# A change to a kernel

A Trainium2 kernel in raw Bass. Each change is traced through the code before it is run; then its result is given, and at the end why.

## The inputs

From the reference program:

~~~python
kernel_name = 'mk_adaln_d1_jaxref_r8_70c74a'
_drawn_inputs = setup_inputs
def setup_inputs(seed: int=0):
    np.random.seed(seed)
    _w = jnp.asarray
    def _L0_attn_setup():
        import math
        import jax, jax.numpy as jnp
        import numpy as np
        HEADS = 16
        key = jax.random.key(seed)
        k1, k2, k3, k4, k5 = jax.random.split(key, 5)
        B, S, D = (2, 256, 128)
        return {'x': jax.random.normal(k1, (B, S, D), dtype=jnp.float32), 'Wqkv': jax.random.normal(k2, (3 * D, D), dtype=jnp.float32) * (1.0 / math.sqrt(D)), 'bqkv': jax.random.normal(k3, (3 * D,), dtype=jnp.float32) * 0.02, 'Wo': jax.random.normal(k4, (D, D), dtype=jnp.float32) * (1.0 / math.sqrt(D)), 'bo': jax.random.normal(k5, (D,), dtype=jnp.float32) * 0.02}
    _L0_attn_in = _L0_attn_setup()
    def _L0_ffn_setup():
        import jax, jax.numpy as jnp
        import numpy as np
        K_TOP = 2
        key = jax.random.key(seed)
        k1, k2, k3 = jax.random.split(key, 3)
        B, S, H, E = (4, 256, 128, 8)
        hidden_states = jax.random.normal(k1, (B, S, H), dtype=jnp.float32)
        router_w = jax.random.normal(k2, (E, H), dtype=jnp.float32) * 0.02
        expert_weights = jax.random.normal(k3, (E, H, H), dtype=jnp.float32) * 0.02
        return {'hidden_states': hidden_states, 'router_w': router_w, 'expert_weights': expert_weights}
    _L0_ffn_in = _L0_ffn_setup()
    _L0_c = _w((lambda *s: np.random.randn(*s).astype(np.float32) * 0.05)(4, 128))
    _L0_wmod = _w((lambda *s: np.random.randn(*s).astype(np.float32) * 0.05)(128, 6 * 128) * 128 ** (-0.5))
    _d = {'L0_attn_x': _L0_attn_in['x'], 'L0_attn_Wqkv': _L0_attn_in['Wqkv'], 'L0_attn_bqkv': _L0_attn_in['bqkv'], 'L0_attn_Wo': _L0_attn_in['Wo'], 'L0_attn_bo': _L0_attn_in['bo'], 'L0_ffn_router_w': _L0_ffn_in['router_w'], 'L0_ffn_expert_weights': _L0_ffn_in['expert_weights'], 'L0_c': _L0_c, 'L0_wmod': _L0_wmod}
    _x0 = _d['L0_attn_x']
    _d['L0_attn_x'] = jax.random.normal(jax.random.fold_in(jax.random.key(seed), 1), (4, 1024, 128), dtype=_x0.dtype)
    del _x0
    return _d
def setup_inputs(seed=0):
    import zlib
    import numpy as np
    out = dict(_drawn_inputs(seed))
    spreads = {}
    factors = {'L0_attn_bqkv': 26.499, 'L0_attn_bo': 8.0}
    for name, (base, spread) in spreads.items():
        noise = np.random.default_rng([zlib.crc32(name.encode()), seed]).standard_normal(out[name].shape)
        drawn = base * np.exp(spread * noise) if base else spread * noise
        out[name] = jnp.asarray(drawn.astype(out[name].dtype))
    for name, factor in factors.items():
        out[name] = (out[name] * factor).astype(out[name].dtype)
    return out
~~~

## The kernel

This version passes the check below. Parts that the changes do not touch are left out, as marked.

~~~python
from contextlib import ExitStack
import concourse.bass as bass
from concourse import mybir
ALU = mybir.AluOpType
ACT = mybir.ActivationFunctionType
AX = mybir.AxisListType
F32 = mybir.dt.float32
F32R = mybir.dt.float32r
U32 = mybir.dt.uint32
I32 = mybir.dt.int32
P = 128
HEADS = 16
# ... lines 13 to 19 left out
def reached(eng, sem, count):
    if not isinstance(count, int) or count > 0:
        eng.wait_ge(sem, count)
# ... lines 23 to 27 left out
def spread(ap, axis, n):
    ap = ap.unsqueeze(axis)
    shape = list(ap.shape)
    shape[axis] = n
    return ap.broadcast_to(shape)
def adaln_block(nc, x, Wqkv, bqkv, Wo, bo, router_w, expert_w, c, wmod, out):
    B, S, D = x.shape
    hd = D // HEADS
    J = HEADS
    R = S // HEADS
    G = P // R
    T = B * S // P
    TB = S // P
    NE = router_w.shape[0]
    TOK = R * J
    KT = TOK // P
    HALF = TOK // 2
    JH = J // 2
# ... lines 46 to 48 left out
    PIECES = ((0, 2), (2, 4), (4, 6), (6, 8))
# ... lines 50 to 55 left out
    with ExitStack() as ctx:
        def sb(name, shape, dt=F32):
            return ctx.enter_context(nc.sbuf_tensor(name, shape, dt))
        def sem(name):
            return ctx.enter_context(nc.semaphore(name))
        x_all = sb("x_all", [P, T, D])
        out_all = sb("out_all", [P, T, D])
        ident = sb("ident", [P, P])
# ... lines 64 to 118 left out
        attn = sb("attn", [P, 8, R])
# ... lines 120 to 122 left out
        valsT = sb("valsT", [P, P])
# ... lines 124 to 126 left out
        moments2 = sb("moments2", [P, 2])
        var_eps2 = sb("var_eps2", [P, 1])
        rstd2 = sb("rstd2", [P, 1])
# ... lines 130 to 136 left out
        router_p = sb("router_p", [P, NE])
# ... lines 138 to 143 left out
        pair_w = sb("pair_w", [P, 2])
        pair_pw = sb("pair_pw", [P, 2])
        bias_w = sb("bias_w", [P, 1])
        coef0 = sb("coef0", [P, NE])
        coef1 = sb("coef1", [P, NE])
        coef = sb("coef", [P, NE])
        weighted = sb("weighted", [P, 2, NE, D])
# ... lines 151 to 159 stand in the diff
        ps_side = ctx.enter_context(nc.psum_tensor("ps_side", [P, 512], F32))
        x_first, x_early, x_rest, c_loaded, wmod_loaded, w_loaded, bqkv_loaded, small_loaded, experts_loaded = (
# ... lines 162 to 168 stand in the diff
        dve_consts = sem("dve_consts")
        setup_dve, setup_pe, setup_act, bv_ready = sem("setup_dve"), sem("setup_pe"), sem("setup_act"), sem("bv_ready")
        experts_are_gated = sem("experts_are_gated")
        names = """
            stats1_done moments1_done var1_done rstd1_done xhat_done xhatT_done hT_done qk_ps_done v_ps_done
            qkT_done qk_hi_done qk_parts_done values_done
            squares_done norms_done norm_max_done normT_done norm_top_done bounded_done
            attn_saved sums_inv_done valsT_done attn_proj_done x_gated_done x1_done
            stats2_done moments2_done var2_done rstd2_done x1hat_done x1hatT_done h2T_done logits_done
# ... lines 178 to 184 stand in the diff
        probs_ready = [[sem(f"probs_ready_{k}_{g}") for g in range(G)] for k in range(KT)]
        pv_done = [sem(f"pv_done_{k}") for k in range(KT)]
        experts_done = [sem(f"experts_done_{n}") for n in range(4)]
        weighted_done = [sem(f"weighted_done_{n}") for n in range(4)]
        M_PE, M_DVE = G * KT + 1, G * KT + 3 + 2 * G
        m_scores, m_taken = sem("m_scores"), sem("m_taken")
        def tiles(eng, tile):
# ... lines 192 to 199 left out
        def slot(k, g):
            return 2 if g == 0 else k % 2
        def plus(eng, t, n):
            return t + n if isinstance(t, int) else eng.snap(t + n)
        def times(eng, t, n):
            return t * n if isinstance(t, int) else eng.to_reg(t * n)
        def batch_of(eng, t):
# ... lines 207 to 215 stand in the diff
            reached(eng, q_loaded, loaded_before)
            for h in range(2):
                rows = qk_parts[h * R:(h + 1) * R, 0].bitcast(F32).rearrange("p a (g r) -> p a g r", g=G)
                for place, a in enumerate((0, 1, 0)):
                    if 3 * h + place not in copies:
                        continue
                    eng.dma_start(q_scr[h, :, place].rearrange("g p r -> p g r"), rows[:, a]).then_inc(q_written, 16)
        def read_q(eng, n1, parity, stacks=range(4)):
            q_count, scores_before = times(eng, n1, 96), times(eng, plus(eng, n1, -2), 1)
            reached(eng, scores_ready[KT - 1][G - 1], scores_before)
            reached(eng, q_written, q_count)
            for g in range(G):
# ... lines 228 to 234 left out
        def store(eng, y1, y):
# ... lines 236 to 238 left out
            if isinstance(y, int):
                eng.dma_start(dst, src).then_inc(out_stored, 16)
            else:
                eng.dma_start(dst.rearrange("t p d -> p t d"), src).then_inc(out_stored, 16)
        def write_attn(eng, w1, rows):
            loaded_before = times(eng, plus(eng, w1, -1), 32)
            reached(eng, ev["attn_saved"], w1)
            reached(eng, a_loaded, loaded_before)
            for n in rows:
                g, h, q = n // 2, n % 2, 32 * n
                eng.dma_start(a_scr[8 * h:8 * h + 8, :, g, :].rearrange("j m r -> m j r"), attn[q:q + hd + 1]).then_inc(a_written, 16)
        block = ctx.enter_context(nc.Block())
        @block.sync
        def _(sp):
            sp.dma_start(c_in[:], c).then_inc(c_loaded, 16)
            sp.dma_start(wmod_in[:, 0:2 * D], wmod[:, 0:2 * D]).then_inc(wmod_loaded, 16)
            sp.dma_start(x_all[:, 0:1, :], x_tiles[:, 0:1, :]).then_inc(x_first, 16)
            sp.dma_start(wqkv_in[:], Wqkv.rearrange("(k p) i -> p k i", p=P)).then_inc(w_loaded, 16)
            bias_parts = bqkv.rearrange("(h i c d o) -> c h d i o", h=2, c=3, d=hd, o=1)
            for h in range(2):
                sp.dma_start(bqk_cols[h * R:(h + 1) * R, 0:1], bias_parts[0, h], allow_slow_non_contiguous=True).then_inc(bias_cols_loaded, 16)
            sp.dma_start(bqk_cols[:, 1:2], bqkv.rearrange("(j c d o) -> c d j o", c=3, d=hd, o=1)[1],
                         allow_slow_non_contiguous=True).then_inc(bias_cols_loaded, 16)
            sp.dma_start(bqkv_rows[:], bqkv.partition_broadcast(P)).then_inc(bqkv_loaded, 16)
            sp.dma_start(x_all[:, 1:4, :], x_tiles[:, 1:4, :]).then_inc(x_early, 16)
            sp.dma_start(wmod_in[:, 2 * D:6 * D], wmod[:, 2 * D:6 * D]).then_inc(wmod_loaded, 16)
            sp.dma_start(wo_in[:], Wo).then_inc(small_loaded, 16)
            sp.dma_start(router_in[:], router_w).then_inc(small_loaded, 16)
            sp.dma_start(bo_rows[:], bo.partition_broadcast(P)).then_inc(small_loaded, 16)
            def write_k(n1):
# ... lines 269 to 272 left out
                for g in range(G):
                    sp.dma_start(k_scr[g].rearrange("a p r -> p a r"), src[:, :, g * R:(g + 1) * R]).then_inc(k_written, 16)
            def read_k(n1, parity):
# ... lines 276 to 278 left out
                for g in range(G):
                    rows = k_scr[g].rearrange("a (d j) r -> (a d) (j r)", d=hd)
                    for h in range(2):
                        p0 = 64 * g + 32 * h
                        sp.dma_start(key_stack[p0:p0 + 32, parity].bitcast(F32).rearrange("p j r -> p (j r)"),
                                     spread(rows, 1, 2)).then_inc(k_loaded, 16)
            def prologue():
# ... lines 286 to 289 left out
                sp.dma_start(experts_in[:], expert_w.rearrange("e h o -> h e o")).then_inc(experts_loaded, 16)
# ... lines 291 to 293 left out
            def read_attn(w1):
                vals_before = times(sp, plus(sp, w1, -1), 1)
                written = times(sp, w1, 64)
                reached(sp, a_written, written)
                reached(sp, ev["valsT_done"], vals_before)
                rows = a_scr.rearrange("j m g r -> j m (g r)")
                sp.dma_start(sums[:], rows[:, hd:hd + 1].broadcast_to([J, hd, P])).then_inc(a_loaded, 16)
                sp.dma_start(attnT[:], rows[:, 0:hd]).then_inc(a_loaded, 16)
            def tile(t, parity, before, after):
                if before:
                    read_attn(t)
                if after >= 2:
                    n1 = plus(sp, t, 3)
                    write_k(n1)
                    write_q(sp, n1)
                    read_k(n1, parity)
                    read_q(sp, n1, parity)
# ... lines 311 to 318 stand in the diff
        @block.gpsimd
        def _(pool):
            g = nc.gpsimd
            g.memset(ident[:], 0.0).then_inc(ident0, 1)
            pool.wait_ge(ident0, 1)
            g.affine_select(out=ident[:], in_=ident[:], compare_op=ALU.not_equal, fill=1.0, base=0,
                            pattern=[[-1, P]], channel_multiplier=1).then_inc(ident_ready, 1)
            for e in range(NE):
# ... lines 327 to 330 left out
            def rstd(u1, stats, var_eps, out_, done_in, done_var, done_out):
                reached_apart(pool, ev[done_in], u1, x_rest, 16)
                g.tensor_scalar(var_eps[:], stats[:, 1:2], EPS, 1.0, ALU.add, ALU.mult).then_inc(ev[done_var], 1)
                reached(pool, ev[done_var], u1)
                g.tensor_tensor(out_[:], var_eps[:], minus_half[:], ALU.pow).then_inc(ev[done_out], 1)
            def squares_of_tile(u1):
                reached(pool, ev["qkT_done"], u1)
                flat, src = squares[:].rearrange("p c t -> p (c t)"), qkT[:].rearrange("p c t -> p (c t)")
                g.tensor_tensor(flat, src, src, ALU.mult).then_inc(ev["squares_done"], 1)
# ... lines 340 to 344 left out
            def gated_x(y, y1):
# ... lines 346 to 352 left out
                g.tensor_tensor(dst, src, bias, ALU.add).then_inc(ev["x_gated_done"], 1)
            def router_tail(y1):
                reached_apart(pool, ev["pair_w_done"], y1, x_rest, 16)
                g.tensor_scalar(coef0[:], expert_ids[:], top_idf[:, 0:1], pair_w[:, 0:1], ALU.is_equal, ALU.mult)\
                    .then_inc(ev["coef0_done"], 1)
                g.tensor_scalar(coef1[:], expert_ids[:], top_idf[:, 1:2], pair_w[:, 1:2], ALU.is_equal, ALU.mult)\
                    .then_inc(ev["coef1_done"], 1)
            def router_coef(y1):
# ... lines 361 to 364 left out
                g.tensor_tensor(coef[:], coef0[:], coef1[:], ALU.add).then_inc(ev["coef_done"], 1)
            def mix_eight(y1, ring):
                reached(pool, weighted_done[2], y1)
                reached(pool, weighted_done[3], y1)
                g.tensor_tensor(mix4[:], weighted[:, ring, 0:4, :], weighted[:, ring, 4:8, :], ALU.add).then_inc(ev["mix4_done"], 1)
                reached(pool, ev["mix4_done"], y1)
                g.tensor_tensor(mix2[:], mix4[:, 0:2, :], mix4[:, 2:4, :], ALU.add).then_inc(ev["mix2_done"], 1)
            def mix_two(y, y1, ring):
                reached(pool, ev["mix2_done"], y1)
                g.tensor_tensor(mixed[:], mix2[:, 0, :], mix2[:, 1, :], ALU.add).then_inc(ev["mixed_done"], 1)
                reached(pool, ev["mixed_done"], y1)
                reached(pool, ev["base_done"], y1)
                if isinstance(y, int):
                    g.tensor_tensor(out_all[:, y, :], base[:, ring, :], mixed[:], ALU.add).then_inc(ev["out_done"], 1)
                else:
                    g.tensor_tensor(out_all[:, bass.ds(y, 1), :], base[:, ring:ring + 1, :],
                                    mixed[:].rearrange("p (a d) -> p a d", a=1), ALU.add).then_inc(ev["out_done"], 1)
            def tile(t, parity, before, after, past=0):
# ... lines 383 to 395 left out
                if past < 4 <= before:
                    mix_two(plus(pool, t, -4), plus(pool, t, -3), parity)
# ... lines 398 to 401 left out
            rstd(1, moments1, var_eps1, rstd1, "moments1_done", "var1_done", "rstd1_done")
            squares_of_tile(1)
            for n1 in (2, 3):
                rstd(n1, moments1, var_eps1, rstd1, "moments1_done", "var1_done", "rstd1_done")
            squares_of_tile(2)
            tiles(pool, body)
            router_tail(T - 2)
# ... lines 409 to 423 stand in the diff
            nc.scalar.activation(c_exp[:], cT[:], ACT.Exp, scale=-1.0).then_inc(setup_act, 1)
            def router(y1):
                reached(act, ev["logits0_done"], y1)
                nc.scalar.activation(router_exp[:], logits0[:], ACT.Exp).then_inc(ev["router_exp_done"], 1)
            def tile(t, parity, before, after):
                t1 = plus(act, t, 1)
                for k in range(KT):
                    for g in range(G):
                        reached(act, scores_ready[k][g], t1)
                        reached(act, pv_done[(k - RING) % KT], t if k < RING else t1)
                        nc.scalar.activation(probs[:, k % RING, g, :], ps_scores[:, slot(k, g), :], ACT.Exp, scale=SCALE)\
                            .then_inc(probs_ready[k][g], 1)
                        if before and 5 <= k * G + g < 9:
                            write_attn(act, t, (k * G + g - 5,))
                        if after == 0 and k == KT - 1 and g == 0:
                            router(t - 1)
                    if k == 0 and before >= 3:
                        router(plus(act, t, -2))
                    if k == 3 and before == 0:
                        read_q(act, 2, 1)
                if before == 4:
                    store(act, plus(act, t, -3), plus(act, t, -4))
# ... lines 446 to 479 stand in the diff
        @block.tensor
        def _(pe):
            def keep_warm(n, dst=ps_scores[:, 0, 0:P]):
                for _ in range(n):
                    nc.tensor.matmul(dst, ident[:], ident[:], start=True, stop=True)
            def modulation(chunk):
                return nc.tensor.matmul(ps_attn[:, chunk * B:(chunk + 1) * B], wmod_in[:, chunk * D:(chunk + 1) * D],
                                        siluT[:], start=True, stop=True)
            def setup_first():
                pe.wait_ge(ident_ready, 1)
                keep_warm(2)
                pe.wait_ge(c_loaded, 16)
                nc.tensor.transpose(ps_attn[:, 0:B], c_in[:], ident[0:B, 0:B]).then_inc(setup_pe, 1)
                keep_warm(2)
                pe.wait_ge(w_loaded, 16)
                for k in range(3):
                    mm = nc.tensor.transpose(ps_scores[:, 2, k * P:(k + 1) * P], wqkv_in[:, k, :], ident[:])
                mm.then_inc(setup_pe, 1)
# ... lines 498 to 502 left out
            def setup_columns():
# ... lines 504 to 509 left out
                nc.tensor.transpose(ps_attn[:, 2 * P:3 * P], wo_in[:], ident[:]).then_inc(setup_pe, 1)
            def setup_gates(k):
                pe.wait_ge(setup_dve, SETUP_COLUMNS)
                for b in range(B):
                    mm = nc.tensor.matmul(ps_side[:, b * D:(b + 1) * D], gate_cols[:, k * B + b:k * B + b + 1].broadcast_to([P, P]),
                                          ident[:], start=True, stop=True)
                mm.then_inc(setup_pe, 1)
            def a_transpose(z1):
                reached(pe, ev["xhat_done"], z1)
                nc.tensor.transpose(ps_side[:, 0:P], xhat[:], ident[:]).then_inc(ev["xhatT_done"], 1)
            def a_project_qk(n1, ring):
                reached(pe, ev["hT_done"], n1)
                for c in range(2):
                    mm = nc.tensor.matmul(ps_side[:, c * P:(c + 1) * P], wqkT[:, c, :], hT[:, ring, :], start=True, stop=True)
                mm.then_inc(ev["qk_ps_done"], 1)
            def a_project_v(u1, ring, col):
                for n in range(G):
                    for odd in range(2):
                        mm = nc.tensor.matmul(ps_side[odd * R:(odd + 1) * R, col + n * R:col + (n + 1) * R],
                                              hT[:, ring, n * R:(n + 1) * R], wvT[:, odd].rearrange("p k d -> p (k d)"),
                                              start=True, stop=True)
                mm.then_inc(ev["v_ps_done"], 1)
            def a_norms(ps, n1):
                reached(pe, ev["squares_done"], n1)
                for n in range(2):
                    mm = nc.tensor.matmul(ps[:, n * J:(n + 1) * J], squares[:, n, :], head_sum[:, n, :], start=True, stop=True)
                mm.then_inc(ev["norms_done"], 1)
            def a_normT(ps, u1):
                reached(pe, ev["norm_max_done"], u1)
                nc.tensor.matmul(ps, norm_max[:].broadcast_to([P, P]), ident_r[:], start=True, stop=True).then_inc(ev["normT_done"], 1)
            def exact_maxima(t, parity):
# ... lines 541 to 543 left out
                for n in range(G * KT):
# ... lines 545 to 548 left out
                    for hh in range(2):
                        mm = nc.tensor.matmul(ps_scores[:, n % 2, hh * HALF:(hh + 1) * HALF],
# ... lines 551 to 553 left out
                    mm.then_inc(m_scores, 1)
                reached(pe, m_taken, taken0 + (1 + G * KT + 3))
                for g in range(G):
                    for k in range(KT):
                        p0 = 64 * g + 32 * (k // 4)
                        mm = nc.tensor.matmul(ps_scores[p0:p0 + 2, g, (k % 4) * P:(k % 4 + 1) * P],
                                              max_parts[:, g * KT + k, :], ident[:], start=True, stop=True,
                                              tile_position=(0, p0))
                mm.then_inc(m_scores, 1)
                reached(pe, m_taken, taken0 + (1 + M_DVE))
            def scores(t, t1, parity, k, exact):
# ... lines 565 to 568 left out
                for g in range(G):
                    for h in range(2):
                        p0 = 64 * g + 32 * h
                        out_ = ps_scores[:, slot(k, g), h * HALF:(h + 1) * HALF]
                        mm = nc.tensor.matmul(out_, key_stack[p0:p0 + 32, parity, 2 * k:2 * k + 2, :].rearrange("p j r -> p (j r)"),
                                              query_stack[p0:p0 + 32, parity, :, :].rearrange("p i r -> p (i r)"),
                                              start=True, stop=not exact, tile_position=(p0, 0))
                        if exact:
                            mm = nc.tensor.matmul(out_, ones[p0:p0 + 2, :], max_rows[p0:p0 + 2, :],
                                                  start=False, stop=True, tile_position=(p0, 0))
                    if exact or h == 1:
                        mm.then_inc(scores_ready[k][g], 1)
            def weigh(t, t1, parity, k):
                if k == 0:
                    reached(pe, ev["attn_saved"], t)
                    reached(pe, ev["values_done"], t1)
                for g in range(G):
                    reached(pe, probs_ready[k][g], t1)
                    for h in range(2):
                        q = 32 * (2 * g + h)
                        mm = nc.tensor.matmul(ps_attn[q:q + 32, :], values[:, parity, g, k, :],
                                              probs[:, k % RING, g, h * HALF:(h + 1) * HALF],
                                              start=(k == 0), stop=(k == KT - 1), tile_position=(0, q))
                mm.then_inc(pv_done[k], 1)
            def c_project(ps, y1, b):
                reached_apart(pe, ev["valsT_done"], y1, setup_dve, SETUP_ALL)
                rhs = wo_gated[:, b, :] if isinstance(b, int) else wo_gated[:, bass.ds(b, 1), :].rearrange("p a d -> p (a d)")
                nc.tensor.matmul(ps[:, 0:P], valsT[:], rhs, start=True, stop=True).then_inc(ev["attn_proj_done"], 1)
            def c_transpose(ps, y1):
                reached(pe, ev["x1hat_done"], y1)
                nc.tensor.transpose(ps[:, 0:P], x1hat[:], ident[:]).then_inc(ev["x1hatT_done"], 1)
            def c_logits(ps, y1, ring):
                reached(pe, ev["h2T_done"], y1)
                nc.tensor.matmul(ps[:, P:P + NE], h2T[:, ring, :], routerT[:], start=True, stop=True)\
                    .then_inc(ev["logits_done"], 1)
            def c_experts(ps, y, b, ring, piece):
                e0, e1 = PIECES[piece]
                if piece == 0:
                    pe.wait_ge(experts_are_gated, min(y + 1, B) if isinstance(y, int) else B)
                if isinstance(b, int):
                    rhs = experts_gated[:, b, e0:e1, :].rearrange("p e d -> p (e d)")
                else:
                    rhs = experts_gated[:, bass.ds(b, 1), e0:e1, :].rearrange("p a e d -> p (a e d)")
                nc.tensor.matmul(ps[:, 4 * P - (e1 - e0) * D:4 * P], h2T[:, ring, :], rhs, start=True, stop=True)\
                    .then_inc(experts_done[piece], 1)
# ... lines 614 to 687 left out
            def tile(t, parity, before, after):
# ... lines 689 to 701 left out
                for k in range(0, KT, 2):
# ... lines 703 to 710 left out
                    if k == 4:
# ... lines 712 to 714 left out
                        side2(ps_side, at, batch, parity, before, after, 0)
                    if k == 6:
                        drained2(at, before, after, 0)
                        side3(ps_side, at, batch, parity, before, after, 0)
                    with pe.If(flag == 0):
                        between_sides(at, parity, before, k + 1, True)
                    with pe.Else():
                        between_sides(at, parity, before, k + 1, False)
            def finish():
# ... lines 724 to 763 stand in the diff
            a_project_qk(1, 0)
            a_project_v(1, 0, 2 * P)
            setup_columns()
            reached(pe, ev["qkT_done"], 1)
            reached(pe, ev["values_done"], 1)
            pe.wait_ge(dve_consts, 2)
            a_norms(ps_scores[:, 1, 0:2 * J], 1)
            a_normT(ps_scores[:, 1, HALF:HALF + P], 1)
# ... lines 772 to 775 left out
            a_norms(ps_side[:, P + NE:P + NE + 2 * J], 2)
# ... lines 777 to 779 left out
        def _(dve):
# ... lines 781 to 794 left out
            def a_xhat(z, z1):
# ... lines 796 to 799 left out
                v.tensor_scalar(dst, src, moments1[:, 0:1], rstd1[:], ALU.subtract, ALU.mult).then_inc(ev["xhat_done"], 1)
# ... lines 801 to 807 left out
            def a_qk(n1):
                reached(dve, ev["qk_ps_done"], n1)
                v.tensor_tensor(qkT[:], ps_side[:, 0:2 * P].rearrange("p (c t) -> p c t", c=2), spread(bqk_cols[:], 2, P),
                                ALU.add).then_inc(ev["qkT_done"], 1)
# ... lines 812 to 825 left out
            def a_norm_max(ps, n1):
                reached(dve, ev["norms_done"], n1)
                v.tensor_reduce(norm_max[:], ps, AX.X, ALU.max).then_inc(ev["norm_max_done"], 1)
# ... lines 829 to 834 left out
            def exact_maxima(t, t1, parity):
                reached_apart(dve, ev["bounded_done"], t1, x_first, 16)
                is_bounded = dve.value_load(bounded_int[0:1, parity, :], min_val=0, max_val=1)
                with dve.If(is_bounded == 0):
                    scores0, taken0 = plus(dve, t, 0) * M_PE, plus(dve, t, 0) * M_DVE
                    for n in range(G * KT):
                        reached(dve, m_scores, scores0 + (n + 1))
                        v.tensor_reduce(row_max[:, n:n + 1], ps_scores[:, n % 2, :], AX.X, ALU.max).then_inc(m_taken, 1)
                    reached(dve, m_taken, taken0 + (1 + G * KT))
                    v.tensor_scalar(max_neg[:], row_max[:], -1.0, None, ALU.mult)
                    v.tensor_scalar(max_hi[:], row_max[:], -1.0, None, ALU.mult).then_inc(m_taken, 1)
# ... lines 846 to 849 left out
                    for g in range(G):
                        for h in range(2):
                            rows = slice(64 * g + 32 * h, 64 * g + 32 * h + 2)
                            v.tensor_copy(max_rows[rows, :], ps_scores[rows, g, 0:HALF]).then_inc(m_taken, 1)
                with dve.Else():
                    dve.sem_inc(m_taken, M_DVE)
            def c_save(y1):
# ... lines 857 to 859 left out
                v.tensor_copy(attn[:].rearrange("p j r -> p (j r)"), ps_attn[:]).then_inc(ev["attn_saved"], 1)
            def c_vals(y1):
                loaded = times(dve, y1, 32)
                reached(dve, a_loaded, loaded)
                v.reciprocal(sums_inv[:], sums[:]).then_inc(ev["sums_inv_done"], 1)
                reached(dve, ev["sums_inv_done"], y1)
                v.tensor_tensor(valsT[:], attnT[:], sums_inv[:], ALU.mult).then_inc(ev["valsT_done"], 1)
            def c_x1(ps, y1, ring):
                reached(dve, ev["attn_proj_done"], y1)
                reached(dve, ev["x_gated_done"], y1)
                v.tensor_tensor(x1[:, ring, :], ps[:, 0:P], x_gated[:], ALU.add).then_inc(ev["x1_done"], 1)
                reached(dve, ev["x1_done"], y1)
                v.bn_stats(stats2[:], x1[:, ring, :]).then_inc(ev["stats2_done"], 1)
                reached_apart(dve, ev["stats2_done"], y1, x_rest, 16)
                v.bn_aggr(moments2[:], stats2[:]).then_inc(ev["moments2_done"], 1)
            def c_x1hat(y1, ring):
                reached(dve, ev["rstd2_done"], y1)
                reached(dve, ev["moments2_done"], y1)
                v.tensor_scalar(x1hat[:], x1[:, ring, :], moments2[:, 0:1], rstd2[:], ALU.subtract, ALU.mult)\
                    .then_inc(ev["x1hat_done"], 1)
            def c_h2T(ps, y, y1, ring):
                experts_before = plus(dve, y1, -2)
                reached(dve, ev["x1hatT_done"], y1)
                reached(dve, experts_done[3], experts_before)
                v.tensor_scalar(h2T[:, ring, :], ps[:, 0:P], mod_col(y, 3), mod_col(y, 2), ALU.mult, ALU.add)\
                    .then_inc(ev["h2T_done"], 1)
            def c_logits(ps, y1):
                logits = ps[:, P:P + NE]
                reached_apart(dve, ev["logits_done"], y1, x_rest, 16)
                v.max(top_logits[:], logits).then_inc(ev["top_logits_done"], 1)
                reached(dve, ev["top_logits_done"], y1)
                v.tensor_scalar(logits0[:], logits, top_logits[:, 0:1], None, ALU.subtract).then_inc(ev["logits0_done"], 1)
            def c_router_top(y1):
# ... lines 893 to 908 left out
                v.tensor_scalar(pair_eps[:], pair_sum[:], TOP_EPS, None, ALU.add).then_inc(ev["pair_eps_done"], 1)
            def c_router_weights(y1):
                reached(dve, ev["pair_eps_done"], y1)
                v.reciprocal(pair_inv[:], pair_eps[:]).then_inc(ev["pair_inv_done"], 1)
                reached(dve, ev["pair_inv_done"], y1)
                reached(dve, ev["top_idf_done"], y1)
                v.tensor_scalar(pair_w[:], top_p[:, 0:2], pair_inv[:], None, ALU.mult).then_inc(ev["pair_w_done"], 1)
            def c_router_base(y, y1, ring):
                reached(dve, ev["pair_w_done"], y1)
                v.tensor_tensor(pair_pw[:], top_p[:, 0:2], pair_w[:], ALU.mult).then_inc(ev["pair_pw_done"], 1)
                reached(dve, ev["pair_pw_done"], y1)
                v.tensor_tensor(bias_w[:], pair_pw[:, 0:1], pair_pw[:, 1:2], ALU.add).then_inc(ev["bias_w_done"], 1)
# ... lines 921 to 925 left out
                v.scalar_tensor_tensor(out=base[:, ring, :], in0=gate, scalar=bias_w[:], in1=x1[:, ring, :], op0=ALU.mult,
                                       op1=ALU.add).then_inc(ev["base_done"], 1)
            def c_weigh(ps, y1, ring, piece):
                e0, e1 = PIECES[piece]
                mix_before = plus(dve, y1, -2)
                reached(dve, experts_done[piece], y1)
                if piece == 0:
                    reached(dve, ev["coef_done"], y1)
                    reached(dve, ev["mix4_done"], mix_before)
                v.tensor_tensor(weighted[:, ring, e0:e1, :],
                                ps[:, 4 * P - (e1 - e0) * D:4 * P].rearrange("p (e d) -> p e d", d=D),
                                spread(coef[:, e0:e1], 2, D), ALU.mult).then_inc(weighted_done[piece], 1)
# ... lines 938 to 969 left out
            def tile(banks, t, parity, before, after, past):
# ... lines 971 to 1015 left out
                if after >= 0 and before:
                    c_vals(t)
                written3(at, before, after, past)
                if after >= 2:
                    a_norm_max(banks[3][:, P + NE:P + NE + 2 * J], at[3])
                if after >= 3:
                    a_hT(at[3], at[4], 1 - parity)
                if past < 2 <= before:
                    c_logits(banks[3], at[-1])
                if past < 3 <= before:
                    c_weigh(banks[3], at[-2], 1 - parity, 1)
                if after == 0:
# ... lines 1028 to 1079 stand in the diff
                return v.tensor_scalar(dst, src, float(k % 2), None, ALU.add)
            def prologue():
                a_hT(0, 1, 0)
                dve.wait_ge(bias_cols_loaded, 16 * 3)
                reached(dve, ev["v_ps_done"], 1)
                a_qk(1)
                a_qk_parts(0, 1)
# ... lines 1087 to 1089 left out
                a_norm_max(ps_scores[:, 1, 0:2 * J], 1)
# ... lines 1091 to 1102 left out
            def head_sums():
# ... lines 1104 to 1106 left out
                v.tensor_reduce(head_rows[:, 1], ident[:].rearrange("p (d j) -> p j d", d=hd), AX.X, ALU.add).then_inc(dve_consts, 1)
# ... lines 1108 to 1180 left out
~~~

## The check

Each version is built for the chip and then run in the instruction-level simulator with its race detector on. The run must end, and the outputs must be finite and agree with the reference within bounds. A version can fail by a data race, a semaphore race, a deadlock, NaN or inf, wrong values, a read of memory that it has not written, or a refusal by the build. The simulator fills memory that was never written with NaN and refuses most reads of bytes that still belong to an earlier tile.

## Change 1, to the kernel above

~~~diff
--- before.py
+++ after.py
@@ -151,9 +151,9 @@
         mix4 = sb("mix4", [P, 4, D])
         mix2 = sb("mix2", [P, 2, D])
         mixed = sb("mixed", [P, D])
-        tail_pairs = sb("tail_pairs", [P, 2, 2, D])
-        tail_four = sb("tail_four", [P, 2, D])
-        tail_sum = sb("tail_sum", [P, D])
+        coef_last = sb("coef_last", [P, NE])
+        last_inv = sb("last_inv", [R, 2 * G, JH])
+        last_rows = sb("last_rows", [R, 2 * G, JH, hd])
         base = sb("base", [P, 2, D])
         ps_scores = ctx.enter_context(nc.psum_tensor("ps_scores", [P, SLOTS, TOK], F32))
         ps_attn = ctx.enter_context(nc.psum_tensor("ps_attn", [P, 512], F32))
@@ -162,7 +162,7 @@
             sem("x_first"), sem("x_early"), sem("x_rest"), sem("c_loaded"), sem("wmod_loaded"), sem("w_loaded"), sem("bqkv_loaded"),
             sem("small_loaded"), sem("experts_loaded"))
         bias_cols_loaded = sem("bias_cols_loaded")
-        out_stored, out_last = sem("out_stored"), sem("out_last")
+        out_stored = sem("out_stored")
         k_written, q_written, k_loaded, q_loaded = sem("k_written"), sem("q_written"), sem("k_loaded"), sem("q_loaded")
         a_written, a_loaded = sem("a_written"), sem("a_loaded")
         ident0, ident_ready, pool_consts = sem("ident0"), sem("ident_ready"), sem("pool_consts")
@@ -178,7 +178,7 @@
             top_logits_done logits0_done router_exp_done router_sum_done router_inv_done router_p_done top_p_done top_id_done
             top_idf_done pair_sum_done pair_eps_done pair_inv_done pair_w_done pair_pw_done bias_w_done
             coef0_done coef1_done coef_done
-            tail_mix_done base_done mix4_done mix2_done mixed_done out_done
+            attn_half_saved last_rowsT_done last_inv_done last_rows_done last_valsT_done experts_summed base_done mix4_done mix2_done mixed_done out_done
         """.split()
         ev = {n: sem(n) for n in names}
         scores_ready = [[sem(f"scores_ready_{k}_{g}") for g in range(G)] for k in range(KT)]
@@ -207,9 +207,14 @@
             return t // TB if isinstance(t, int) else eng.snap(t // TB, min_val=0, max_val=B - 1)
         def tail_bank(n):
             return ps_scores[:, n // 2, (n % 2) * HALF:(n % 2 + 1) * HALF]
-        TAIL_BANKS = {(T - 4, 2): 0, (T - 4, 3): 1, (T - 3, 0): 2, (T - 3, 1): 3, (T - 3, 2): 4, (T - 3, 3): 5,
-                      (T - 2, 0): 0, (T - 2, 1): 1, (T - 2, 2): 2, (T - 2, 3): 3,
-                      (T - 1, 0): 4, (T - 1, 1): 5, (T - 1, 2): 0, (T - 1, 3): 1}
+        TAIL_BANKS = {(T - 4, 2): 0, (T - 4, 3): 1, (T - 3, 0): 2, (T - 3, 1): 3, (T - 3, 2): 0, (T - 3, 3): 1,
+                      (T - 2, 0): 2, (T - 2, 1): 3, (T - 2, 2): 0, (T - 2, 3): 1, (T - 1, 1): 2, (T - 1, 2): 3, (T - 1, 3): 0}
+        LAST_ROWS = ps_scores[0:R, 2, :].rearrange("r (i n m) -> r n i m", i=JH, n=2 * G)
+        def tail_piece(y, piece):
+            return ps_side if (y, piece) == (T - 1, 0) else tail_bank(TAIL_BANKS[y, piece])
+        def tail_sum(y):
+            place = (y - (T - 4)) // 2
+            return tail_bank(4 + y % 2)[:, place * D:(place + 1) * D]
         def write_q(eng, n1, copies=range(6)):
             loaded_before = times(eng, plus(eng, n1, -1), 64)
             reached(eng, ev["qk_parts_done"], n1)
@@ -311,8 +316,6 @@
             prologue()
             sp.dma_start(x_all[:, 4:T, :], x_tiles[:, 4:T, :]).then_inc(x_rest, 16)
             tiles(sp, tile)
-            write_attn(sp, T, (2, 3))
-            read_attn(T)
             for y in range(T - 4, T - 1):
                 store(sp, y + 1, y)
             sp.wait_ge(out_stored, 16 * T)
@@ -409,15 +412,9 @@
             rstd(T - 1, moments2, var_eps2, rstd2, "moments2_done", "var2_done", "rstd2_done")
             router_coef(T - 2)
             gated_x(T - 1, T)
-            mix_eight(T - 3, 0)
-            mix_two(T - 4, T - 3, 0)
+            rstd(T, moments2, var_eps2, rstd2, "moments2_done", "var2_done", "rstd2_done")
             router_tail(T - 1)
             router_coef(T - 1)
-            rstd(T, moments2, var_eps2, rstd2, "moments2_done", "var2_done", "rstd2_done")
-            mix_eight(T - 2, 1)
-            mix_two(T - 3, T - 2, 1)
-            mix_eight(T - 1, 0)
-            mix_two(T - 2, T - 1, 0)
         @block.scalar
         def _(act):
             act.wait_ge(setup_dve, SETUP_CT)
@@ -446,34 +443,40 @@
             write_q(act, 1, (0, 1, 2, 3))
             read_q(act, 1, 0, (0, 1, 2))
             def weigh(y, piece):
-                y1, ring, ps, (e0, e1) = y + 1, y % 2, tail_bank(TAIL_BANKS[y, piece]), PIECES[piece]
+                y1, ring, ps, (e0, e1) = y + 1, y % 2, tail_piece(y, piece), PIECES[piece]
+                factors = coef_last if y == T - 1 else coef
                 reached(act, experts_done[piece], y1)
                 reached(act, ev["coef_done"], y1)
-                reached(act, ev["mix4_done"], y1 - 2)
+                if y < T - 2:
+                    reached(act, ev["mix4_done"], y1 - 2)
+                else:
+                    reached(act, ev["experts_summed"], y - (T - 3))
                 for e in range(e0, e1):
                     ins = nc.scalar.activation(weighted[:, ring, e, :], ps[:, 4 * P - (e1 - e) * D:4 * P - (e1 - e - 1) * D], ACT.Copy,
-                                               scale=coef[:, e:e + 1])
+                                               scale=factors[:, e:e + 1])
                 ins.then_inc(weighted_done[piece], 1)
             def save():
                 reached(act, pv_done[KT - 1], T)
                 reached(act, a_written, 64 * (T - 1))
-                nc.scalar.activation(attn[:].rearrange("p j r -> p (j r)"), ps_attn[:], ACT.Copy).then_inc(ev["attn_saved"], 1)
+                nc.scalar.activation(attn[:, 0:4].rearrange("p j r -> p (j r)"), ps_attn[:, 0:4 * R], ACT.Copy)\
+                    .then_inc(ev["attn_half_saved"], 1)
+                nc.scalar.activation(attn[:, 4:8].rearrange("p j r -> p (j r)"), ps_attn[:, 4 * R:8 * R], ACT.Copy)\
+                    .then_inc(ev["attn_saved"], 1)
             def store_last():
-                reached(act, out_last, 1)
+                reached(act, ev["out_done"], T)
                 act.dma_start(out_tiles[T - 1], out_all[:, T - 1, :]).then_inc(out_stored, 16)
             tiles(act, tile)
             save()
-            write_attn(act, T, (0, 1))
             weigh(T - 4, 2)
             weigh(T - 4, 3)
             weigh(T - 3, 0)
             weigh(T - 3, 1)
             weigh(T - 3, 2)
+            weigh(T - 3, 3)
             router(T - 1)
-            weigh(T - 3, 3)
+            router(T)
             for piece in range(4):
                 weigh(T - 2, piece)
-            router(T)
             weigh(T - 1, 2)
             weigh(T - 1, 3)
             store_last()
@@ -724,40 +727,61 @@
                 for k in (KT - 2, KT - 1):
                     weigh(T - 1, T, 1, k)
                 def experts(y, piece):
-                    c_experts(tail_bank(TAIL_BANKS[y, piece]), y, y // TB, y % 2, piece)
+                    c_experts(tail_piece(y, piece), y, y // TB, y % 2, piece)
+                def sum_experts(y):
+                    for piece in range(4):
+                        reached(pe, weighted_done[piece], y + 1)
+                    for e in range(NE):
+                        mm = nc.tensor.matmul(tail_sum(y), ident[:], weighted[:, y % 2, e, :], start=(e == 0), stop=(e == NE - 1))
+                    mm.then_inc(ev["experts_summed"], 1)
                 reached(pe, weighted_done[1], T - 3)
                 c_project(ps_side, T - 1, (T - 2) // TB)
                 experts(T - 4, 2)
                 experts(T - 4, 3)
+                reached(pe, ev["attn_half_saved"], 1)
+                for i in range(JH):
+                    if i == 4:
+                        reached(pe, ev["attn_saved"], T)
+                    mm = nc.tensor.transpose(ps_scores[0:R, 2, i * P:(i + 1) * P], attn[:, i, :], ident[:])
+                mm.then_inc(ev["last_rowsT_done"], 1)
                 experts(T - 3, 0)
                 experts(T - 3, 1)
+                reached(pe, ev["last_rows_done"], 1)
+                for g in range(G):
+                    mm = nc.tensor.transpose(ps_attn[:, 3 * P + g * R:3 * P + (g + 1) * R],
+                                             last_rows[:, 2 * g:2 * g + 2].rearrange("r h i d -> r (h i d)"), ident[0:R, 0:R])
+                mm.then_inc(ev["last_valsT_done"], 1)
                 c_transpose(ps_side[:, P:2 * P], T - 1)
-                experts(T - 3, 2)
-                experts(T - 3, 3)
+                c_project(ps_attn, T, (T - 1) // TB)
                 c_logits(ps_side[:, P:3 * P], T - 1, 0)
                 reached(pe, weighted_done[2], T - 3)
+                experts(T - 3, 2)
+                reached(pe, weighted_done[3], T - 3)
+                experts(T - 3, 3)
+                sum_experts(T - 4)
+                reached(pe, weighted_done[0], T - 2)
                 experts(T - 2, 0)
-                reached(pe, weighted_done[3], T - 3)
+                keep_warm(2, tail_bank(5)[:, 2 * P:3 * P])
+                c_transpose(ps_attn[:, P:2 * P], T)
+                reached(pe, weighted_done[1], T - 2)
                 experts(T - 2, 1)
-                reached(pe, weighted_done[0], T - 2)
-                experts(T - 2, 2)
-                reached(pe, weighted_done[1], T - 2)
-                experts(T - 2, 3)
-                reached(pe, weighted_done[3], T - 2)
-                keep_warm(4, tail_bank(5)[:, 0:P])
-                reached(pe, ev["attn_saved"], T)
-                c_project(ps_attn, T, (T - 1) // TB)
-                keep_warm(5, tail_bank(5)[:, 0:P])
-                c_transpose(ps_attn[:, P:2 * P], T)
                 c_logits(ps_attn[:, P:3 * P], T, 1)
                 reached(pe, weighted_done[2], T - 2)
+                experts(T - 2, 2)
+                reached(pe, weighted_done[3], T - 2)
+                experts(T - 2, 3)
+                sum_experts(T - 3)
                 experts(T - 1, 0)
-                reached(pe, weighted_done[3], T - 2)
+                reached(pe, weighted_done[0], T - 1)
                 experts(T - 1, 1)
-                reached(pe, weighted_done[0], T - 1)
+                reached(pe, weighted_done[1], T - 1)
                 experts(T - 1, 2)
-                reached(pe, weighted_done[1], T - 1)
+                reached(pe, weighted_done[2], T - 1)
                 experts(T - 1, 3)
+                reached(pe, ev["out_done"], T - 3)
+                sum_experts(T - 2)
+                reached(pe, ev["out_done"], T - 2)
+                sum_experts(T - 1)
             setup_first()
             a_transpose(1)
             pe.wait_ge(setup_dve, SETUP_WQKV)
@@ -1028,52 +1052,61 @@
                     c_router_top(t - 1)
                     c_router_weights(t - 1)
                     c_router_base(t - 2, t - 1, parity)
-            def c_coef(y1):
-                reached(dve, weighted_done[3], y1 - 1)
-                reached(dve, ev["pair_w_done"], y1)
+            def last_values():
+                reached(dve, ev["last_rowsT_done"], 1)
+                v.reciprocal(last_inv[:], LAST_ROWS[:, :, :, hd]).then_inc(ev["last_inv_done"], 1)
+                reached(dve, ev["last_inv_done"], 1)
+                v.tensor_tensor(last_rows[:], LAST_ROWS[:, :, :, 0:hd], spread(last_inv[:], 3, hd), ALU.mult)\
+                    .then_inc(ev["last_rows_done"], 1)
+            def last_valsT():
+                reached(dve, ev["last_valsT_done"], 1)
+                v.tensor_copy(valsT[:], ps_attn[:, 3 * P:4 * P]).then_inc(ev["valsT_done"], 1)
+            def last_coef():
+                reached(dve, ev["coef_done"], T - 1)
+                reached(dve, ev["pair_w_done"], T)
                 v.tensor_scalar(coef0[:], expert_ids[:], top_idf[:, 0:1], pair_w[:, 0:1], ALU.is_equal, ALU.mult)\
                     .then_inc(ev["coef0_done"], 1)
                 v.tensor_scalar(coef1[:], expert_ids[:], top_idf[:, 1:2], pair_w[:, 1:2], ALU.is_equal, ALU.mult)\
                     .then_inc(ev["coef1_done"], 1)
-                reached(dve, ev["coef0_done"], y1)
-                reached(dve, ev["coef1_done"], y1)
-                v.tensor_tensor(coef[:], coef0[:], coef1[:], ALU.add).then_inc(ev["coef_done"], 1)
-            def mix_last():
-                reached(dve, weighted_done[0], T)
-                reached(dve, weighted_done[1], T)
-                v.tensor_tensor(tail_pairs[:, 0], weighted[:, 1, 0:2, :], weighted[:, 1, 2:4, :], ALU.add)\
-                    .then_inc(ev["tail_mix_done"], 1)
-                reached(dve, weighted_done[2], T)
-                reached(dve, weighted_done[3], T)
-                v.tensor_tensor(tail_pairs[:, 1], weighted[:, 1, 4:6, :], weighted[:, 1, 6:8, :], ALU.add)\
-                    .then_inc(ev["tail_mix_done"], 1)
-                reached(dve, ev["tail_mix_done"], 2)
-                v.tensor_tensor(tail_four[:], tail_pairs[:, 0], tail_pairs[:, 1], ALU.add).then_inc(ev["tail_mix_done"], 1)
-                reached(dve, ev["tail_mix_done"], 3)
-                v.tensor_tensor(tail_sum[:], tail_four[:, 0, :], tail_four[:, 1, :], ALU.add).then_inc(ev["tail_mix_done"], 1)
-                reached(dve, ev["tail_mix_done"], 4)
-                reached(dve, ev["base_done"], T)
-                v.tensor_tensor(out_all[:, T - 1, :], base[:, 1, :], tail_sum[:], ALU.add).then_inc(out_last, 1)
+                reached(dve, ev["coef0_done"], T)
+                reached(dve, ev["coef1_done"], T)
+                v.tensor_tensor(coef_last[:], coef0[:], coef1[:], ALU.add).then_inc(ev["coef_done"], 1)
+            def last_weigh(piece):
+                e0, e1 = PIECES[piece]
+                reached(dve, experts_done[piece], T)
+                reached(dve, ev["coef_done"], T)
+                reached(dve, ev["experts_summed"], 2)
+                v.tensor_tensor(weighted[:, 1, e0:e1, :], tail_piece(T - 1, piece)[:, 2 * P:4 * P].rearrange("p (e d) -> p e d", d=D),
+                                spread(coef_last[:, e0:e1], 2, D), ALU.mult).then_inc(weighted_done[piece], 1)
+            def add_experts(y):
+                reached(dve, ev["out_done"], y)
+                reached(dve, ev["experts_summed"], y - (T - 5))
+                reached(dve, ev["base_done"], y + 1)
+                v.tensor_tensor(out_all[:, y, :], base[:, y % 2, :], tail_sum(y), ALU.add).then_inc(ev["out_done"], 1)
             def last():
                 c_x1(ps_side, T - 1, 0)
+                last_values()
                 c_x1hat(T - 1, 0)
+                last_valsT()
                 c_h2T(ps_side[:, P:2 * P], T - 2, T - 1, 0)
+                c_x1(ps_attn, T, 1)
                 c_logits(ps_side[:, P:3 * P], T - 1)
+                c_x1hat(T, 1)
                 c_router_top(T - 1)
-                c_vals(T)
+                c_h2T(ps_attn[:, P:2 * P], T - 1, T, 1)
                 c_router_weights(T - 1)
-                c_x1(ps_attn, T, 1)
+                c_logits(ps_attn[:, P:3 * P], T)
+                add_experts(T - 4)
                 c_router_base(T - 2, T - 1, 0)
-                c_x1hat(T, 1)
-                c_h2T(ps_attn[:, P:2 * P], T - 1, T, 1)
-                c_logits(ps_attn[:, P:3 * P], T)
                 c_router_top(T)
                 c_router_weights(T)
-                c_coef(T)
+                last_coef()
+                add_experts(T - 3)
                 for piece in range(2):
-                    c_weigh(tail_bank(TAIL_BANKS[T - 1, piece]), T, 1, piece)
+                    last_weigh(piece)
                 c_router_base(T - 1, T, 1)
-                mix_last()
+                add_experts(T - 2)
+                add_experts(T - 1)
             def save_modulation(k, chunk):
                 dst = mod_tab[:].rearrange("p (b i) k -> p b i k", i=TB)[:, :, :, k]
                 src = spread(ps_attn[:, chunk * B:(chunk + 1) * B], 2, TB)
~~~

### Trace

1. The diff, hunk by hunk.
   - SBUF: `tail_*` goes; `coef_last` [128,8], `last_inv` [64,4,8] and `last_rows` [64,4,8,8] arrive.
   - Semaphores: `out_last` and `tail_mix_done` go; `attn_half_saved`, `last_rowsT_done`, `last_inv_done`, `last_rows_done`, `last_valsT_done` and `experts_summed` arrive.
   - `TAIL_BANKS` is remapped: expert pieces use banks 0-3 of `ps_scores`, (T-1,0) uses `ps_side`, and `tail_sum` uses banks 4/5.
   - SP loses the last write_attn/read_attn. Pool loses the tail mixes.
   - ACT: `save` is split, `weigh` gets new waits and `coef_last`, and the order changes.
   - PE: transposes of `attn`, `sum_experts` and a new order.
   - DVE: `last_values`, `last_valsT`, `last_coef`, `last_weigh` and `add_experts` replace `c_coef`, `c_weigh` and `mix_last`.

2. Constants: T=32, R=64, G=2, JH=8, hd=8, P=128. Rings: y=28→0, 29→1, 30→0, 31→1. Removed SBUF is 2048+1024+512 bytes per partition. Added is 32+128+1024, so usage shrinks.

3. Is the on-chip transpose the right layout? `attn[32n+m, i, r]` has n=2g+h and j = 8h+i. For i=0, PE writes `ps_scores[0:64,2,0:128]`; for i=3, 384:512; for i=7, 896:1024. `LAST_ROWS` splits (i n m) as 8·4·32, so m=8 is the sum row and m=0..7 the values, as in the old `rows[:, hd:hd+1]`. The second transpose takes (h i d), giving partition 8j+d, and columns g·64+r. That equals the old `attnT`.

4. Are these operands legal? `LAST_ROWS[...,0:hd]` has three free dims; the in1 operand comes from SBUF, so only one tensor input is in PSUM, as the Trainium skill's PSUM page demands. Outputs are fp32, starting at partition 0. Each transpose output is 512 or 256 bytes and stays inside one bank.

5. Are PSUM banks 4/5 free for the transposes? The last scores in slot 2 (k=7, g=0) are read by exp, and PE's `weigh(T-1, T, 1, k)` waits `probs_ready[7][0]`. `attn_half_saved` gates i=0..3, and `attn_saved` ≥ 32 gates i=4. `ps_attn` is then overwritten only after both save halves: closed. `valsT_done` was 31 after the loop and `last_valsT` makes it 32, which `c_project(ps_attn, T, ...)` needs.

6. Deadlock? ACT's weigh(29,2) needs PE past `last_rows_done`, valsT 32 and h2T 31. DVE supplies these in order: c_x1(31), last_values, c_x1hat(31), last_valsT, c_h2T(31). That h2T waits `experts_done[3]` ≥ 29, from (28,3), issued earlier. c_router_top(31) needs ACT router(31), which follows weigh(29,3), whose PE work waits only `weighted_done[3]` ≥ 29. c_h2T(32) needs `experts_done[3]` ≥ 30, from (29,3). weigh(30,·) needs `experts_summed` ≥ 1 and `coef_done` ≥ 31, reached through Pool. The final sums wait `out_done` 29 and 30, raised by add_experts(28) and (29). No cycle appears in the printed lines.

7. Are the sum banks safe? tail_sum(28) is bank 4 cols 0:128, (29) bank 5 cols 0:128, (30) bank 4 cols 128:256, (31) bank 5 cols 128:256. Sum 28 follows `last_rows_done`. Sum 30 waits `out_done` ≥ 29, after DVE has read bank 4; sum 31 waits ≥ 30. The `keep_warm` in bank 5 is earlier PE work. Closed.

8. `coef_last`: DVE writes it after `coef_done` ≥ 31 and `pair_w_done` ≥ 32; readers wait `coef_done` ≥ 32. Pool's increment to 31 precedes DVE's to 32 through that wait. `coef0`/`coef1` are ordered the same way. The Pool wait protecting `coef` is in left-out lines 361-364.

9. ps_side for (31,0): PE writes cols 256:512, where DVE read the logits of tile 31 (y1). PE earlier waits h2T_done ≥ 32 in `c_logits(ps_attn[:, P:3P], T, 1)`, and DVE issues that h2T after c_logits(31), whose second read carries a completion count that ACT router(31) and then c_router_top(31) depend on. Closed.

10. Which engine raises `weighted_done[0]`? ACT's weigh(29,0) brings it to 30 and ACT's weigh(30,0) to 31. DVE's `last_weigh(0)` raises it to 32. PE waits `reached(pe, weighted_done[0], T - 1)`, value 31, before `experts(T - 1, 1)`, which overwrites bank 2. Bank 2 is what weigh(30,0) reads. Can DVE's increment arrive before ACT's?

11. last_weigh(0) waits `experts_done[0]` ≥ 32, `coef_done` ≥ 32 and `experts_summed` ≥ 2.
    - PE reaches experts(31,0) after sum_experts(29). Its waits so far on `weighted_done` are at most 30, that is y=29; none needs weigh(30,·).
    - `coef_done` 32 comes from DVE itself, after `pair_w_done` 32, which rests on ACT's router(32). In ACT's list `router(T)` stands before the loop `weigh(T - 2, piece)`, so it gives no ordering after weigh(30,0).
    - `add_experts(T - 3)` waits `experts_summed` ≥ 2 and `out_done` 29: again y=29 at latest.

    So nothing makes DVE's increment follow ACT's. The old `c_coef` began with `reached(dve, weighted_done[3], y1 - 1)`, value 31, so all of ACT's weigh(30,·) preceded it. That wait left with the block.

12. Consequence: with `weighted_done[0]` at 30, PE issues experts(31,0) and stops at ≥ 31. Either ACT's weigh(30,0) or DVE's last_weigh(0) can supply the 31. If DVE is first, PE writes bank 2 while ACT may still read it. The same applies to `weighted_done[1]`: ACT's weigh(30,1) and DVE's last_weigh(1), with PE waiting ≥ 31 before bank 3 is reused. Pieces 2 and 3 are raised by ACT alone in the tail, so they are clean.

13. Does timing hide it? After router(32), ACT goes straight to weigh(30,0), with its inputs (experts 30, `coef_done` 31) likely ready, while DVE still has the router top, weights and coefficients to do. Values would probably come out right in a run, but nothing enforces the order, and the engines are independent apart from semaphores (the Trainium skill's architecture page).

14. Weighing: layout, banks and values trace correctly, and no cycle was found. The one open fault is `weighted_done[0]` and `[1]`, raised by two unordered engines under PE waits of T-1. The bank 2 overlap is its consequence, met only through that wait. The forecast is a report of a semaphore race.

Verdict before the run: it fails with a semaphore race (chance of passing: 12 in 100).

### Result

The version failed with a semaphore race.

~~~text
SemaphoreRace: DVE (I-6855) increments semaphore 232:weighted_done_0 from 31 to 32 and is not ordered after PE (I-5100)'s wait for it >= 31, which can be met by Activation (I-1419) (incremented it to 31) and also by this update: on hardware the wait may pass after either.
~~~

## Trying a fix

Steps 10 to 12 found this fault. DVE I-6855 is `last_weigh(0)`, raising `weighted_done_0` from 31 to 32; Activation I-1419 is `weigh(T - 2, 0)`; PE I-5100 waits for 31. DVE must follow Activation's increment. Piece 1 needs the same order, so the wait belongs inside `last_weigh`.

~~~diff
--- before.py
+++ after.py
@@ -1075,4 +1075,5 @@
                 e0, e1 = PIECES[piece]
                 reached(dve, experts_done[piece], T)
+                reached(dve, weighted_done[piece], T - 1)
                 reached(dve, ev["coef_done"], T)
                 reached(dve, ev["experts_summed"], 2)
~~~

Each DVE increment to 32 now follows Activation's to 31, so it follows every increment that PE's wait for 31 counted. Activation's `weigh(T - 2, 0)` and `weigh(T - 2, 1)` need experts issued before the last tile's, `coef_done` 31 and the first expert sum; none needs `last_weigh`, so no cycle appears. No count or memory total changes. The remaining risk is a second fault, in the reordered tail or in left-out guards on `pair_w` and `coef`. Chance of passing: 82 in 100.

The patched version passed the check.

The run shows that the race is gone and that the check found no second fault behind it; the patched version was not run on a chip. The sentence that DVE must follow Activation's increment is too strict: an order after PE's wait for 31 would also have been enough, and was not tried. The patch cures the fault with one wait per piece. It gives up any overlap between `last_weigh` of a piece and ACT's `weigh(T - 2, piece)` for the same piece. No run tested piece 1 alone, so its need rests on the code. Pieces 2 and 3 need no such wait, since ACT alone raises them in the tail.

## Why change 1 failed

For a wait for at least a count, an increment that the wait did not count is safe when it is ordered after the wait, or after the increments that were counted; ordered after neither, it races when it can meet the wait in their place. Before the change, the first wait of `c_coef` gave the second kind of order, because ACT weighs piece 3 of a tile after pieces 0 and 1.

On a chip the engines order only through semaphores, by the architecture page of the Trainium skill. Were DVE first, PE could write `experts(T - 1, 1)` into bank 2 while ACT reads it for `weigh(T - 2, 0)`: wrong data or a PSUM collision (not run).

The trace in hindsight. The forecast was right. Steps 10 and 11 decided it, and both hold against the printed code.

Step 9's order from the logits reads to `experts(T - 1, 0)` holds by PE's wait for h2T_done ≥ 32, since DVE issues that h2T after c_logits(31); it does not need `c_router_top`, whose body is left out. Step 8 rests partly on left-out Pool lines. Step 13's timing is a guess, though the message's 31 to 32 fits it. The result leaves `weighted_done[1]` unnamed; step 12 found the same fault there, and the patched version guards it too.

To carry over. When two engines raise one counted semaphore, check for each wait that every increment it does not count is ordered after the wait or after the increments that it counts, above all where a removed block held a wait that gave this order.
